# A change to a kernel

A Trainium2 kernel in Tile for eight cores. Each change is traced through the code before it is run; then its result is given, and at the end why.

## The reference

~~~python
import numpy as np
import jax
import jax.numpy as jnp
def _softmax(x, axis=-1):
    return jax.nn.softmax(x, axis=axis)
def _gelu(x):
    return jax.nn.gelu(x, approximate=True)
def _silu(x):
    return jax.nn.silu(x)
def _sigmoid(x):
    return jax.nn.sigmoid(x)
def _layernorm(x, axis=-1, eps=1e-05):
    m = jnp.mean(x, axis=axis, keepdims=True)
    v = jnp.var(x, axis=axis, keepdims=True)
    return (x - m) / jnp.sqrt(v + eps)
def _scatter_add(tgt, idx, src, axis=0):
    return tgt.at[idx].add(src)
def _segment_sum(src, seg, n):
    return jax.ops.segment_sum(src, seg, n)
kernel_name = 'mk_seq_postln_d1_jaxref_r4_c38f5d'
def setup_float32(seed: int=0):
    np.random.seed(seed)
    _w = jnp.asarray
    def _L0_attn_setup():
        import jax, jax.numpy as jnp
        import numpy as np
        import math
        B, L, E, H, K = (4, 256, 256, 16, 64)
        D = E // H
        def _attend(q, in_proj_weight, in_proj_bias, out_w, out_b, rel_pe):
            b, l, e = q.shape
            h, d = (H, D)
            qkv = q @ in_proj_weight.T + in_proj_bias
            qh, kh, vh = jnp.split(qkv, 3, axis=-1)
            qh = qh.reshape(b, l, h, d).transpose(0, 2, 1, 3)
            kh = kh.reshape(b, l, h, d).transpose(0, 2, 1, 3)
            vh = vh.reshape(b, l, h, d).transpose(0, 2, 1, 3)
            qh = qh / math.sqrt(d)
            scores = jnp.einsum('bhid,bhjd->bhij', qh, kh)
            pos = jnp.arange(l)
            rel = jnp.clip(pos[None, :] - pos[:, None], -K, K) + K
            bias_r = jnp.einsum('bhid,rd->bhir', qh, rel_pe)
            bias = jnp.take_along_axis(bias_r, jnp.broadcast_to(rel[None, None], (b, h, l, l)), axis=-1)
            attn = jax.nn.softmax(scores + bias, axis=-1)
            out = jnp.einsum('bhij,bhjd->bhid', attn, vh)
            out = out.transpose(0, 2, 1, 3).reshape(b, l, e)
            return out @ out_w.T + out_b
        key = jax.random.key(0)
        ks = jax.random.split(key, 4)
        s = 1.0 / math.sqrt(E)
        return {'q': jax.random.normal(ks[0], (B, L, E), dtype=jnp.float32), 'in_proj_weight': jax.random.normal(ks[1], (3 * E, E), dtype=jnp.float32) * s, 'in_proj_bias': jnp.zeros((3 * E,), dtype=jnp.float32), 'out_w': jax.random.normal(ks[2], (E, E), dtype=jnp.float32) * s, 'out_b': jnp.zeros((E,), dtype=jnp.float32), 'rel_pe': jax.random.normal(ks[3], (2 * K + 1, D), dtype=jnp.float32) * (1.0 / math.sqrt(D))}
    _L0_attn_in = _L0_attn_setup()
    def _L0_ffn_setup():
        import jax, jax.numpy as jnp
        import numpy as np
        def _binarize(w):
            alpha = jax.lax.stop_gradient(jnp.mean(jnp.abs(w), axis=1, keepdims=True))
            bw = alpha * jnp.sign(w)
            return w + jax.lax.stop_gradient(bw - w)
        key = jax.random.key(0)
        k1, k2, k3, k4, k5 = jax.random.split(key, 5)
        D, H = (256, 1024)
        x = jax.random.normal(k1, (64, 196, D), dtype=jnp.float32)
        w1 = jax.random.normal(k2, (H, D), dtype=jnp.float32) * 0.02
        b1 = jax.random.normal(k3, (H,), dtype=jnp.float32) * 0.02
        w2 = jax.random.normal(k4, (D, H), dtype=jnp.float32) * 0.02
        b2 = jax.random.normal(k5, (D,), dtype=jnp.float32) * 0.02
        return {'x': x, 'w1': w1, 'b1': b1, 'w2': w2, 'b2': b2}
    _L0_ffn_in = _L0_ffn_setup()
    _d = {'L0_attn_q': _L0_attn_in['q'], 'L0_attn_in_proj_weight': _L0_attn_in['in_proj_weight'], 'L0_attn_in_proj_bias': _L0_attn_in['in_proj_bias'], 'L0_attn_out_w': _L0_attn_in['out_w'], 'L0_attn_out_b': _L0_attn_in['out_b'], 'L0_attn_rel_pe': _L0_attn_in['rel_pe'], 'L0_ffn_w1': _L0_ffn_in['w1'], 'L0_ffn_b1': _L0_ffn_in['b1'], 'L0_ffn_w2': _L0_ffn_in['w2'], 'L0_ffn_b2': _L0_ffn_in['b2']}
    _x0 = _d['L0_attn_q']
    _d['L0_attn_q'] = jax.random.normal(jax.random.fold_in(jax.random.key(0), 1), (8, 1024, 256), dtype=_x0.dtype)
    del _x0
    return _d
def reference_float32(L0_attn_q, L0_attn_in_proj_weight, L0_attn_in_proj_bias, L0_attn_out_w, L0_attn_out_b, L0_attn_rel_pe, L0_ffn_w1, L0_ffn_b1, L0_ffn_w2, L0_ffn_b2):
    def _L0_attn_ref(q, in_proj_weight, in_proj_bias, out_w, out_b, rel_pe):
        import jax, jax.numpy as jnp
        import numpy as np
        import math
        B, L, E, H, K = (4, 256, 256, 16, 64)
        D = E // H
        def _attend(q, in_proj_weight, in_proj_bias, out_w, out_b, rel_pe):
            b, l, e = q.shape
            h, d = (H, D)
            qkv = q @ in_proj_weight.T + in_proj_bias
            qh, kh, vh = jnp.split(qkv, 3, axis=-1)
            qh = qh.reshape(b, l, h, d).transpose(0, 2, 1, 3)
            kh = kh.reshape(b, l, h, d).transpose(0, 2, 1, 3)
            vh = vh.reshape(b, l, h, d).transpose(0, 2, 1, 3)
            qh = qh / math.sqrt(d)
            scores = jnp.einsum('bhid,bhjd->bhij', qh, kh)
            pos = jnp.arange(l)
            rel = jnp.clip(pos[None, :] - pos[:, None], -K, K) + K
            bias_r = jnp.einsum('bhid,rd->bhir', qh, rel_pe)
            bias = jnp.take_along_axis(bias_r, jnp.broadcast_to(rel[None, None], (b, h, l, l)), axis=-1)
            attn = jax.nn.softmax(scores + bias, axis=-1)
            out = jnp.einsum('bhij,bhjd->bhid', attn, vh)
            out = out.transpose(0, 2, 1, 3).reshape(b, l, e)
            return out @ out_w.T + out_b
        return _attend(q, in_proj_weight, in_proj_bias, out_w, out_b, rel_pe)
    def _L0_ffn_ref(x, w1, b1, w2, b2):
        import jax, jax.numpy as jnp
        import numpy as np
        def _binarize(w):
            alpha = jax.lax.stop_gradient(jnp.mean(jnp.abs(w), axis=1, keepdims=True))
            bw = alpha * jnp.sign(w)
            return w + jax.lax.stop_gradient(bw - w)
        bw1 = _binarize(w1)
        h = jnp.einsum('bsd,hd->bsh', x, bw1) + b1
        h = jax.nn.gelu(h, approximate=False)
        bw2 = _binarize(w2)
        out = jnp.einsum('bsh,dh->bsd', h, bw2) + b2
        return out
    x = L0_attn_q
    x = _layernorm(x + _L0_attn_ref(x, L0_attn_in_proj_weight, L0_attn_in_proj_bias, L0_attn_out_w, L0_attn_out_b, L0_attn_rel_pe), axis=-1)
    x = _layernorm(x + _L0_ffn_ref(x, L0_ffn_w1, L0_ffn_b1, L0_ffn_w2, L0_ffn_b2), axis=-1)
    return x
_drawn_inputs = setup_float32
def setup_float32(seed=0):
    import zlib
    import numpy as np
    out = dict(_drawn_inputs(seed))
    spreads = {'L0_attn_in_proj_bias': (0.0, 0.1), 'L0_attn_out_b': (0.0, 0.1)}
    factors = {'L0_attn_rel_pe': 5.861, 'L0_ffn_b1': 8.0, 'L0_ffn_b2': 2.923}
    for name, (base, spread) in spreads.items():
        noise = np.random.default_rng([zlib.crc32(name.encode()), seed]).standard_normal(out[name].shape)
        drawn = base * np.exp(spread * noise) if base else spread * noise
        out[name] = jnp.asarray(drawn.astype(out[name].dtype))
    for name, factor in factors.items():
        out[name] = (out[name] * factor).astype(out[name].dtype)
    return out
def setup_inputs():
    return {k: jnp.asarray(v).astype(jnp.bfloat16) for k, v in setup_float32(0).items()}
def reference(**inputs):
    out = reference_float32(**{k: v.astype(jnp.float32) for k, v in inputs.items()})
    return jax.tree.map(lambda v: v.astype(jnp.bfloat16), out)
~~~

## The kernel

This version passes the check below.

~~~python
from concourse import bass, mybir
BF = mybir.dt.bfloat16
F32 = mybir.dt.float32
ACT = mybir.ActivationFunctionType
ALU = mybir.AluOpType
AX = mybir.AxisListType
ET = mybir.EngineType
CH = [(0, 256), (256, 256), (512, 256), (768, 128), (896, 128)]
NCH = len(CH)
EPS = 1e-5
SHIFT = 32.0
DLO, DHI = 1e-20, 1e30
FW = 32
LAG = 3
def input_shard_spec():
    return {"L0_attn_q": (("core_a", "core_b", "hbm"), None, None)}
def kernel(tc, ins, outs):
    nc = tc.nc
    out = outs[0]
    x_d = ins["L0_attn_q"]
    from contextlib import ExitStack
    with ExitStack() as ctx:
        cst = ctx.enter_context(tc.tile_pool(name="cst", bufs=1))
        wrk = ctx.enter_context(tc.tile_pool(name="wrk", bufs=2))
        ppool = ctx.enter_context(tc.tile_pool(name="pp", bufs=12))
        ps = ctx.enter_context(tc.tile_pool(name="ps", bufs=3, space=bass.MemoryType.PSUM))
        pso = ctx.enter_context(tc.tile_pool(name="pso", bufs=1, space=bass.MemoryType.PSUM))
        ctx.enter_context(tc.manual_schedule(engines={ET.PE, ET.Activation, ET.DVE, ET.Pool, ET.SP}))
        def S(dt=F32, shape=(128, 2, 512)):
            return ps.tile(list(shape), dt, tag="S", name="S")
        def MI(dt=F32, shape=(128, 512)):
            return pso.tile(list(shape), dt, tag="MI", name="MI")
        xn_t = cst.tile([128, 8, 256], BF, name="xn_t")
        xr = x_d[:, :, :].rearrange("o (t p) e -> p (o t) e", p=128)
        win = cst.tile([128, 6, 256], BF, name="win")
        wr = ins["L0_attn_in_proj_weight"][:, :].rearrange("(t p) e -> p t e", p=128)
        bin_d = ins["L0_attn_in_proj_bias"]
        pe_d = ins["L0_attn_rel_pe"]
        binq = cst.tile([128, 6], BF, name="binq")
        pe2 = cst.tile([2, 8, 16], BF, name="pe2")
        pe_n = cst.tile([128, 16], BF, name="pe_n")
        bv = cst.tile([128, 256], BF, name="bv")
        wo_n = cst.tile([128, 2, 256], BF, name="wo_n")
        w1_n = wrk.tile([128, 8, 256], BF, tag="tA", name="w1_n", bufs=1)
        w2_n = wrk.tile([128, 2, 1024], BF, tag="tB", name="w2_n", bufs=1)
        b1 = cst.tile([128, 8], BF, name="b1")
        b2 = cst.tile([128, 256], BF, name="b2")
        wo_p = cst.tile([128, 2, 16, 32], BF, name="wo_p")
        nc.sync.dma_start(out=xn_t[:, 0:4, :], in_=xr[:, 0:4, :])
        nc.scalar.dma_start(out=win[:, 0:3:2, :], in_=wr[:, 0:3:2, :])
        nc.gpsimd.dma_start(out=binq[:], in_=bin_d[:].rearrange("(t p) -> p t", p=128), allow_slow_non_contiguous=True)
        nc.scalar.dma_start(out=pe2[:], in_=pe_d[0:129:128, :].unsqueeze(1).to_broadcast([2, 8, 16]))
        nc.sync.dma_start(out=xn_t[:, 4:8, :], in_=xr[:, 4:8, :])
        nc.scalar.dma_start(out=win[:, 4:6, :], in_=wr[:, 4:6, :])
        nc.sync.dma_start(out=pe_n[:], in_=pe_d[0:128, :])
        nc.sync.dma_start(out=bv[:], in_=bin_d[512:768].partition_broadcast(128))
        nc.sync.dma_start(out=win[:, 1:4:2, :], in_=wr[:, 1:4:2, :])
        zt = cst.tile([128, 512], BF, name="zt")
        nc.vector.memset(zt[:], 0.0)
        ident = cst.tile([128, 128], BF, name="ident")
        nc.gpsimd.memset(ident[:], 0.0)
        nc.gpsimd.affine_select(out=ident[:], in_=ident[:], pattern=[[-1, 128]], compare_op=ALU.not_equal,
                                fill=1.0, base=0, channel_multiplier=1)
        hm = cst.tile([128, 8], F32, name="hm")
        nc.gpsimd.memset(hm[:], 1.0)
        nc.gpsimd.affine_select(out=hm[:], in_=hm[:], pattern=[[-16, 8]], compare_op=ALU.is_ge,
                                fill=0.0, base=0, channel_multiplier=1)
        nc.gpsimd.affine_select(out=hm[:], in_=hm[:], pattern=[[16, 8]], compare_op=ALU.is_ge,
                                fill=0.0, base=15, channel_multiplier=-1)
        vaug = cst.tile([128, 8, 16, 32], BF, name="vaug")
        nc.vector.memset(vaug[:], 0.0)
        nc.vector.memset(vaug[:, :, :, 16:17], 1.0)
        m8 = cst.tile([128, 32, 8], BF, name="m8")
        nc.gpsimd.memset(m8[:], 1.0)
        nc.gpsimd.affine_select(out=m8[:], in_=m8[:], pattern=[[0, 32], [-16, 8]], compare_op=ALU.is_ge,
                                fill=0.0, base=0, channel_multiplier=1)
        nc.gpsimd.affine_select(out=m8[:], in_=m8[:], pattern=[[0, 32], [16, 8]], compare_op=ALU.is_ge,
                                fill=0.0, base=15, channel_multiplier=-1)
        halfc = cst.tile([128, 2], F32, name="halfc")
        nc.gpsimd.memset(halfc[:], -0.5)
        nc.gpsimd.memset(wo_p[:], 0.0)
        nc.sync.dma_start(out=wo_n[:], in_=ins["L0_attn_out_w"][:, :].rearrange("(t p) e -> p t e", p=128))
        nc.gpsimd.tensor_copy(out=wo_p[:, :, :, 0:16], in_=wo_n[:].rearrange("p t (h d) -> p t h d", d=16))
        warm = MI()
        for _ in range(8):
            nc.tensor.matmul(warm[:], lhsT=zt[:, 0:128], rhs=zt[:], start=True, stop=True)
        winT = cst.tile([128, 2, 768], BF, name="winT")
        winT4 = winT[:].rearrange("p k (t j) -> p k t j", j=128)
        xT = cst.tile([128, 2, 1024], BF, name="xT")
        qT = [cst.tile([128, 1024], BF, name=f"qT{h}") for h in range(2)]
        kT = [[cst.tile([128, 1024], BF, name=f"kT{h}_{v}") for v in range(3)] for h in range(2)]
        wt = cst.tile([128, 376], BF, name="wt")
        pepad = cst.tile([16, 392], BF, name="pepad")
        kb = cst.tile([128, 2, 3], F32, name="kb")
        qbs, qbds, onorm = {}, {}, {}
        def tr_win(ts, t_, ev, base=0):
            for k in range(2):
                for n, t in enumerate(ts):
                    o = base + (k * 2 + n) * 128
                    nc.tensor.transpose(t_[:, o:o + 128], win[:, t, k * 128:(k + 1) * 128], ident[:])
            d = ts[1] - ts[0]
            ev(out=winT4[:, :, ts[0]:ts[1] + 1:d, :], in_=t_[:, base:base + 512].rearrange("p (k n j) -> p k n j", k=2, n=2))
        def tr_x(th, ev):
            t_ = S(BF, (128, 2048))
            for k in range(2):
                for n in range(4):
                    o = k * 512 + n * 128
                    nc.tensor.transpose(t_[:, o:o + 128], xn_t[:, th * 4 + n, k * 128:(k + 1) * 128], ident[:])
            ev(out=xT[:, :, th * 512:(th + 1) * 512], in_=t_[:, 0:1024].rearrange("p (k i) -> p k i", k=2))
        def proj(t, sl, dst):
            for k in range(2):
                nc.tensor.matmul(dst, lhsT=winT[:, k, t * 128:(t + 1) * 128], rhs=xT[:, k, sl], start=(k == 0), stop=(k == 1))
        qd = ctx.enter_context(tc.tile_pool(name="dr", bufs=1, space=bass.MemoryType.DRAM)).tile([2, 2, 128, 512], BF, name="qd")
        def mkq(h, i0, n, bank=MI):
            q_ = bank()
            proj(h, slice(i0, i0 + n), q_[:, 0:n])
            nc.vector.tensor_scalar(out=qT[h][:, i0:i0 + n], in0=q_[:, 0:n], scalar1=binq[:, h:h + 1], scalar2=0.25, op0=ALU.add, op1=ALU.mult)
            nc.sync.dma_start(out=qd[h, i0 // 512, :, i0 % 512:i0 % 512 + n], in_=qT[h][:, i0:i0 + n])
        def mkqbd(c, h, gs=range(8)):
            i0, w = CH[c]
            if (c, h) not in qbds:
                qbds[(c, h)] = wrk.tile([128, 8, 256], BF, tag="qbd", name="qbd", bufs=3)
            q_ = qbds[(c, h)]
            for g in gs:
                nc.vector.tensor_scalar(out=q_[:, g, 0:w], in0=qT[h][:, i0:i0 + w], scalar1=hm[:, g:g + 1], scalar2=None, op0=ALU.mult)
        def qb_load(c, h):
            i0, w = CH[c]
            qb = qbs[(c, h)] = wrk.tile([128, 8, 256], BF, tag="qb", name="qb", bufs=3)
            for r in range(8):
                nc.sync.dma_start(out=qb[16 * r:16 * r + 16, :, 0:w],
                                  in_=qd[h, i0 // 512, :, i0 % 512:i0 % 512 + w].rearrange("(g d) i -> d g i", d=16))
        def qb_mask(c, h, part):
            w = CH[c][1]
            m8b = m8[:].rearrange("p a b -> p (a b)")[:, 0:w].unsqueeze(1).to_broadcast([128, 4, w])
            sl = qbs[(c, h)][:, 4 * part:4 * part + 4, 0:w]
            nc.vector.tensor_tensor(out=sl, in0=sl, in1=m8b, op=ALU.mult)
        def O_bank(dt=F32, shape=(128, 512)):
            return pso.tile(list(shape), dt, tag="O", name="O")
        t_ = S(BF, (128, 2048))
        tr_win((0, 2), t_, nc.scalar.copy)
        tr_x(0, nc.vector.tensor_copy)
        e_ = MI()
        nc.tensor.matmul(e_[:, 0:2], lhsT=pe2[:].rearrange("p h d -> p (h d)"), rhs=ident[0:2, 0:2], start=True, stop=True)
        edge = cst.tile([128, 2], F32, name="edge")
        nc.vector.tensor_copy(out=edge[:], in_=e_[:, 0:2])
        nc.vector.tensor_copy(out=kb[:, :, 0], in_=binq[:, 2:4])
        nc.vector.tensor_scalar(out=kb[:, 0, 2:3], in0=kb[:, 0, 0:1], scalar1=edge[:, 1:2], scalar2=None, op0=ALU.add)
        mkq(0, 0, 256)
        k_ = O_bank()
        proj(2, slice(0, 512), k_[:])
        nc.scalar.activation(out=kT[0][2][:, 0:512], in_=k_[:], func=ACT.Identity, bias=kb[:, 0, 2:3], scale=1.0)
        mkqbd(0, 0)
        nc.vector.tensor_scalar(out=kT[0][0][:, 0:512], in0=k_[:], scalar1=kb[:, 0, 0:1], scalar2=None, op0=ALU.add)
        tr_x(1, nc.scalar.copy)
        woT = cst.tile([128, 4, 256], BF, name="woT")
        w1T = cst.tile([128, 2, 1024], BF, name="w1T")
        w2T = cst.tile([128, 8, 256], BF, name="w2T")
        al1 = cst.tile([128, 8], F32, name="al1")
        al2 = cst.tile([128, 2], F32, name="al2")
        b1f = cst.tile([128, 8], F32, name="b1f")
        sg1 = wrk.tile([128, 8, 256], BF, tag="tC", name="sg1", bufs=1)
        sg2 = wrk.tile([128, 2, 1024], BF, tag="tD", name="sg2", bufs=1)
        def mkv(tp, bank=MI):
            p_ = bank()
            for b in range(2):
                for k in range(2):
                    nc.tensor.matmul(p_[:, b * 256:(b + 1) * 256], lhsT=xT[:, k, (2 * tp + b) * 128:(2 * tp + b + 1) * 128],
                                     rhs=winT[:, k, 512:768], start=(k == 0), stop=(k == 1))
            nc.vector.tensor_tensor(out=vaug[:, 2 * tp:2 * tp + 2, :, 0:16],
                                    in0=p_[:].rearrange("p (b h d) -> p b h d", b=2, d=16),
                                    in1=bv[:].rearrange("p (h d) -> p h d", d=16).unsqueeze(1).to_broadcast([128, 2, 16, 16]), op=ALU.add)
        def mkwt(bank=MI):
            t_ = bank(BF, (128, 1024))
            nc.tensor.transpose(t_[0:16, 0:128], pe_n[:], ident[:])
            nc.vector.tensor_copy(out=pepad[:, 128:256], in_=t_[0:16, 0:128])
            nc.vector.tensor_copy(out=pepad[:, 0:128], in_=edge[0:16, 0:1].to_broadcast([16, 128]))
            nc.vector.tensor_copy(out=pepad[:, 256:392], in_=edge[0:16, 1:2].to_broadcast([16, 136]))
            for r in range(8):
                nc.sync.dma_start(out=wt[16 * r:16 * r + 16, :], in_=pepad[:, 8 - r:8 - r + 376])
            late_loads()
        def late_loads():
            nc.sync.dma_start(out=wo_p[:, :, 0, 16:17], in_=ins["L0_attn_out_b"][:].rearrange("(t p o) -> p t o", p=128, o=1),
                              allow_slow_non_contiguous=True)
            nc.sync.dma_start(out=w1_n[:], in_=ins["L0_ffn_w1"][:, :].rearrange("(t p) e -> p t e", p=128))
            nc.sync.dma_start(out=w2_n[:], in_=ins["L0_ffn_w2"][:, :].rearrange("(t p) e -> p t e", p=128))
            nc.sync.dma_start(out=b1[:], in_=ins["L0_ffn_b1"][:].rearrange("(t p) -> p t", p=128), allow_slow_non_contiguous=True)
            nc.sync.dma_start(out=b2[:], in_=ins["L0_ffn_b2"][:].partition_broadcast(128))
        def mktrw(ts):
            t_ = MI(BF, (128, 1024))
            tr_win(ts, t_, nc.vector.tensor_copy)
        def mkk(h, n, bank=MI):
            k_ = bank()
            sl = slice(n * 512, (n + 1) * 512)
            proj(2 + h, sl, k_[:])
            nc.vector.tensor_scalar(out=kT[h][0][:, sl], in0=k_[:], scalar1=kb[:, h, 0:1], scalar2=None, op0=ALU.add)
            for v in (2, 1):
                mkkv(h, v, sl)
        def mkkv(h, v, sl):
            nc.vector.tensor_scalar(out=kT[h][v][:, sl], in0=kT[h][0][:, sl], scalar1=edge[:, v - 1:v], scalar2=None, op0=ALU.add)
        def sign_of(dst, src):
            f = "p a b -> p (a b)"
            nc.vector.tensor_scalar(out=dst[:].rearrange(f), in0=src[:].rearrange(f), scalar1=3e38, scalar2=1.0, op0=ALU.mult, op1=ALU.min)
            nc.vector.tensor_scalar(out=dst[:].rearrange(f), in0=dst[:].rearrange(f), scalar1=-1.0, scalar2=None, op0=ALU.max)
        def prep_al1():
            nc.vector.tensor_reduce(out=al1[:], in_=w1_n[:], axis=AX.X, op=ALU.add, apply_absolute_value=True)
            nc.vector.tensor_scalar(out=al1[:], in0=al1[:], scalar1=1.0 / 256, scalar2=None, op0=ALU.mult)
            nc.vector.tensor_copy(out=b1f[:], in_=b1[:])
        def prep_al2():
            nc.vector.tensor_reduce(out=al2[:], in_=w2_n[:], axis=AX.X, op=ALU.add, apply_absolute_value=True)
            nc.vector.tensor_scalar(out=al2[:], in0=al2[:], scalar1=1.0 / 1024, scalar2=None, op0=ALU.mult)
        def scale_sg2():
            for t in range(2):
                nc.vector.tensor_scalar(out=sg2[:, t, :], in0=sg2[:, t, :], scalar1=al2[:, t:t + 1], scalar2=None, op0=ALU.mult)
        def mkwoT():
            t_ = MI(BF, (128, 1024))
            for q in range(4):
                for t in range(2):
                    nc.tensor.transpose(t_[:, (q * 2 + t) * 128:(q * 2 + t + 1) * 128],
                                        wo_p[:, t, 4 * q:4 * q + 4, :].rearrange("p a b -> p (a b)"), ident[:])
            nc.vector.tensor_copy(out=woT[:].rearrange("p q e -> p (q e)"), in_=t_[:])
        def mkw1T(k):
            t_ = MI(BF, (128, 1024))
            for m in range(8):
                nc.tensor.transpose(t_[:, m * 128:(m + 1) * 128], sg1[:, m, k * 128:(k + 1) * 128], ident[:])
            nc.vector.tensor_copy(out=w1T[:, k, :], in_=t_[:])
        def mkw2T(mh):
            t_ = MI(BF, (128, 1024))
            for m in range(4):
                for t in range(2):
                    nc.tensor.transpose(t_[:, (m * 2 + t) * 128:(m * 2 + t + 1) * 128],
                                        sg2[:, t, (mh * 4 + m) * 128:(mh * 4 + m + 1) * 128], ident[:])
            nc.vector.tensor_copy(out=w2T[:, mh * 4:mh * 4 + 4, :].rearrange("p m d -> p (m d)"), in_=t_[:])
        class Unit:
            pass
        def far_units(c, hf, parts):
            def mk(t):
                u = Unit()
                u.nb, u.n, u.segs, pos = 2, 0, [], []
                for jb, v, w0, w in parts:
                    u.segs.append((jb, w0, w, [(2 * (2 * t + b) + pp, b, u.n + pp * w) for b in range(2) for pp in range(2)]))
                    pos.append(u.n)
                    u.n += 2 * w
                def mm(s_):
                    for (jb, v, w0, w), o in zip(parts, pos):
                        for b in range(2):
                            rg = 2 * t + b
                            nc.tensor.matmul(s_[:, b, o:o + 2 * w], lhsT=kT[hf][v][32 * rg:32 * rg + 32, jb * 128:(jb + 1) * 128],
                                             rhs=qbds[(c, hf)][32 * rg:32 * rg + 32, 2 * rg:2 * rg + 2, w0:w0 + w], start=True, stop=True)
                u.mm = mm
                return u
            return [mk(0), mk(1)]
        def near_unit(c, hf, subs):
            u = Unit()
            u.nb, u.n = len(subs), 512
            u.segs = [(jb, s * 64, 64, [(h, b, h * 64) for h in range(8)]) for b, (jb, s, v) in enumerate(subs)]
            def mm(s_):
                for b, (jb, s, v) in enumerate(subs):
                    nc.tensor.matmul(s_[:, b, :], lhsT=kT[hf][v][:, jb * 128:(jb + 1) * 128],
                                     rhs=qbds[(c, hf)][:, :, s * 64:s * 64 + 64], start=True, stop=(v != 0))
                    if v == 0:
                        sv = s_[:, b, :].rearrange("p (h i) -> p h i", i=64)
                        for g in range(8):
                            o = jb * 128 - (CH[c][0] + s * 64 + 8 * g) + 184
                            nc.tensor.matmul(sv[:, :, 8 * g:8 * g + 8], lhsT=wt[:, o:o + 128],
                                             rhs=qbs[(c, hf)][:, :, s * 64 + 8 * g:s * 64 + 8 * g + 8], start=False, stop=(g == 7))
            u.mm = mm
            return u
        def entry(u, p_):
            return [(jb, w0, w, [(h, p_[:, b, o:o + w]) for h, b, o in hs]) for jb, w0, w, hs in u.segs]
        def run(u):
            s_ = S()
            u.mm(s_)
            p_ = ppool.tile([128, 2, 512], BF, tag="P", name="P")
            nc.scalar.activation(out=p_[:, 0:u.nb, 0:u.n], in_=s_[:, 0:u.nb, 0:u.n], func=ACT.Exp, bias=-SHIFT)
            return entry(u, p_)
        def plan(c, hf):
            i0, w = CH[c]
            near, far = [], []
            for jb in ((3, 2, 7, 6, 5, 4, 1, 0) if (c, hf) == (0, 0) else range(7, -1, -1)):
                vs = []
                for s in range(w // 64):
                    lo, hi = 128 * jb - (i0 + 64 * s + 63), 128 * jb + 127 - (i0 + 64 * s)
                    vs.append(1 if hi <= -64 else 2 if lo >= 64 else 0)
                s = 0
                while s < len(vs):
                    e = s
                    while e < len(vs) and vs[e] == vs[s]:
                        e += 1
                    if vs[s] and e - s > 1:
                        far.append((jb, vs[s], 64 * s, 64 * (e - s)))
                    else:
                        near += [(jb, k, vs[s]) for k in range(s, e)]
                    s = e
            if w == 128:
                far = [far[i:i + 2] for i in range(0, len(far), 2)]
            else:
                far = [[f] for f in far]
            far = [far_units(c, hf, f) for f in far]
            ns = [[near_unit(c, hf, near[i:i + 2])] for i in range(0, len(near), 2)]
            res = []
            lead = {(0, 0): 5, (1, 0): 3}.get((c, hf), 1)
            while far or ns:
                res += far[:1]
                far = far[1:]
                lead -= 1
                if lead <= 0 and ns:
                    res += ns[:1]
                    ns = ns[1:]
            return res
        class Acc:
            pass
        def av(acc, entry):
            for jb, w0, w, segs in entry:
                if acc.o is None:
                    acc.o = pso.tile([128, 2, 256], F32, tag="O", name="O")
                for h, ap in segs:
                    cg, qd = h % 4, h // 4
                    nc.tensor.matmul(acc.o[32 * cg:32 * cg + 32, qd, w0:w0 + w], lhsT=vaug[:, jb, acc.hf * 8 + h, :], rhs=ap,
                                     start=cg not in acc.started, stop=False, skip_group_check=True)
                    acc.started.add(cg)
        def osb_copy(acc):
            w = acc.w
            acc.osb = wrk.tile([128, 512], BF, tag="osb", name="osb")
            nc.vector.tensor_copy(out=acc.osb[:, 0:2 * w].rearrange("p (a b) -> p a b", a=2), in_=acc.o[:, :, 0:w])
        def norm_a(acc):
            n = 2 * acc.w
            acc.tp = wrk.tile([128, 512], BF, tag="tp", name="tp")
            nc.vector.transpose(out=acc.tp[:, 0:n], in_=acc.osb[:, 0:n])
            acc.rec = wrk.tile([128, 16], F32, tag="rec", name="rec")
            nc.vector.reciprocal(out=acc.rec[:, 0:n // 32], in_=acc.tp[:, 0:n].rearrange("p (k d) -> p k d", d=32)[:, :, 16])
        dall = cst.tile([128, 16 * 2 * NCH], F32, name="dall")
        dcols = {}
        def keep_den(acc):
            n = 2 * acc.w // 32
            o = dcols[(acc.c, acc.hf)] = max(dcols.values(), default=0)
            dcols[None] = o + n
            nc.vector.tensor_copy(out=dall[:, o:o + n], in_=acc.tp[:, 0:2 * acc.w].rearrange("p (k d) -> p k d", d=32)[:, :, 16])
        def norm_b(acc):
            n = 2 * acc.w
            tn = wrk.tile([128, 512], BF, tag="tn", name="tn")
            nc.vector.tensor_tensor(out=tn[:, 0:n].rearrange("p (k d) -> p k d", d=32),
                                    in0=acc.tp[:, 0:n].rearrange("p (k d) -> p k d", d=32),
                                    in1=acc.rec[:, 0:n // 32].unsqueeze(2).to_broadcast([128, n // 32, 32]), op=ALU.mult)
            on = wrk.tile([128, 512], BF, tag=f"on{acc.hf}", name=f"on{acc.hf}")
            nc.vector.transpose(out=on[:, 0:n], in_=tn[:, 0:n])
            onorm[(acc.c, acc.hf)] = on
        hpre = [cst.tile([128, 8, CH[c][1]], BF, name=f"hpre{c}") for c in range(NCH)]
        xb = [cst.tile([128, CH[c][1] // 128, 256], F32, name=f"xb{c}") for c in range(NCH)]
        fin = [cst.tile([128, CH[c][1] * 2 + (FW if c == NCH - 1 else 0)], BF, name=f"fin{c}") for c in range(NCH)]
        class Ln:
            def __init__(self, r, n):
                self.r, self.n = r, n
                st = wrk.tile([128, 2, 6], F32, tag="st", name="st")
                self.mv = wrk.tile([128, 2, 2], F32, tag="mv", name="mv", bufs=3)
                for t in range(n):
                    nc.vector.bn_stats(out=st[:, t, :], in_=r[:, t, :])
                for t in range(n):
                    nc.vector.bn_aggr(out=self.mv[:, t, :], in_=st[:, t, :])
                ve = wrk.tile([128, 2], F32, tag="ve", name="ve")
                self.rstd = wrk.tile([128, 2], F32, tag="rstd", name="rstd", bufs=3)
                nc.gpsimd.tensor_scalar(out=ve[:, 0:n], in0=self.mv[:, 0:n, 1], scalar1=EPS, scalar2=None, op0=ALU.add)
                nc.gpsimd.tensor_tensor(out=self.rstd[:, 0:n], in0=ve[:, 0:n], in1=halfc[:, 0:n], op=ALU.pow)
            def scale(self, dst):
                for t in range(self.n):
                    nc.vector.tensor_scalar(out=dst[:, t, :], in0=self.r[:, t, :], scalar1=self.mv[:, t, 0:1],
                                            scalar2=self.rstd[:, t:t + 1], op0=ALU.subtract, op1=ALU.mult)
        xns, xnTs, lns = {}, {}, {}
        yps = {}
        def post_y(c, qs=range(4), finish=True):
            i0, w = CH[c]
            nt = w // 128
            if c not in yps:
                yps[c] = MI()
            y_ = yps[c]
            for q in qs:
                for t in range(nt):
                    nc.tensor.matmul(y_[:, t * 256:(t + 1) * 256],
                                     lhsT=onorm[(c, q // 2)][:, (q % 2) * w + t * 128:(q % 2) * w + (t + 1) * 128], rhs=woT[:, q, :],
                                     start=(q == 0 and t == 0), stop=False, skip_group_check=True)
            if not finish:
                return
            r_ = wrk.tile([128, 2, 256], F32, tag="r", name="r")
            nc.vector.tensor_tensor(out=r_[:, 0:nt, :], in0=y_[:, 0:nt * 256].rearrange("p (t e) -> p t e", t=nt),
                                    in1=xn_t[:, i0 // 128:i0 // 128 + nt, :], op=ALU.add)
            lns[c] = Ln(r_, nt)
        def post_x(c, xb_too=True):
            nt = CH[c][1] // 128
            xn = xns[c] = wrk.tile([128, 2, 256], BF, tag="xn", name="xn")
            lns[c].scale(xn)
            if xb_too:
                post_xb(c)
        def post_xb(c):
            xn = xns[c]
            for t in range(CH[c][1] // 128):
                nc.gpsimd.tensor_tensor(out=xb[c][:, t, :], in0=xn[:, t, :], in1=b2[:], op=ALU.add)
        def post_t(c):
            w = CH[c][1]
            t_ = MI(BF, (128, 1024))
            for k in range(2):
                for t in range(w // 128):
                    o = k * w + t * 128
                    nc.tensor.transpose(t_[:, o:o + 128], xns[c][:, t, k * 128:(k + 1) * 128], ident[:])
            xnT = xnTs[c] = wrk.tile([128, 2, 256], BF, tag="xnT", name="xnT")
            nc.vector.tensor_copy(out=xnT[:, :, 0:w], in_=t_[:, 0:2 * w].rearrange("p (k i) -> p k i", k=2))
        def ffn1(c, m, dst):
            for k in range(2):
                nc.tensor.matmul(dst, lhsT=w1T[:, k, m * 128:(m + 1) * 128], rhs=xnTs[c][:, k, 0:CH[c][1]], start=(k == 0), stop=(k == 1))
        def ffn1_evac(c, m, src):
            nc.vector.tensor_scalar(out=hpre[c][:, m, :], in0=src, scalar1=al1[:, m:m + 1],
                                    scalar2=b1f[:, m:m + 1], op0=ALU.mult, op1=ALU.add)
        def post_f(c, mp):
            w = CH[c][1]
            n = 512 // w
            f_ = MI()
            for u in range(n):
                ffn1(c, n * mp + u, f_[:, u * w:(u + 1) * w])
            for u in range(n):
                ffn1_evac(c, n * mp + u, f_[:, u * w:(u + 1) * w])
        def gelu(c):
            nc.scalar.activation(out=hpre[c][:].rearrange("p a b -> p (a b)"), in_=hpre[c][:].rearrange("p a b -> p (a b)"), func=ACT.Gelu)
        def ffn2(c, t, bank=MI):
            y_ = bank()
            for m in range(8):
                nc.tensor.matmul(y_[:, 0:256], lhsT=hpre[c][:, m, t * 128:(t + 1) * 128], rhs=w2T[:, m, :], start=(m == 0), stop=(m == 7))
            r_ = wrk.tile([128, 1, 256], F32, tag="r2", name="r2", bufs=3)
            nc.vector.tensor_tensor(out=r_[:, 0, :], in0=y_[:, 0:256], in1=xb[c][:, t, :], op=ALU.add)
            lns[(c, t)] = Ln(r_, 1)
        def ln2(c, t):
            lns[(c, t)].scale(fin[c][:, t * 256:(t + 1) * 256].unsqueeze(1))
        every = [cst.tile([128, 8, CH[c][1] * 2 + (FW if c == NCH - 1 else 0)], BF, name=f"every{c}") for c in range(NCH)]
        def collective():
            return tc.collective(replica_groups=[list(range(8))], shared_outs=[e[:] for e in every], sems=NCH)
        fast = ctx.enter_context(ExitStack())
        cc = fast.enter_context(collective())
        def send(c, cc=cc):
            cc.remote_dma_broadcast_einops(every[c][:], fin[c][:], remote_sem=cc.sems[c], repeat="R p f -> S p R f")
        def store(c, cc=cc):
            i0, w = CH[c]
            cc.wait_inc(cc.sems[c], 16, acquire=[every[c][:]])
            for t in range(w // 128):
                tok = i0 + t * 128
                nc.sync.dma_start(out=out[:, tok:tok + 128, :].rearrange("r p e -> p r e"), in_=every[c][:, :, t * 256:(t + 1) * 256])
        def S1():
            return S(F32, (128, 512))
        def keep_warm(n, bank=None):
            w_ = (bank or S1)()
            for _ in range(n):
                nc.tensor.matmul(w_[:], lhsT=zt[:, 0:128], rhs=zt[:], start=True, stop=True)
        blocks = [(0, 0), (1, 0), (0, 1), (1, 1)] + [(c, hf) for c in range(2, NCH) for hf in range(2)]
        tasks = {}
        def at(b, s, *fs):
            tasks.setdefault((b, s), []).extend(fs)
        def L(f, *a):
            return lambda: f(*a)
        at(0, 0, L(mktrw, (4, 5))); at(0, 1, L(mkk, 0, 1, O_bank), L(qb_load, 0, 0))
        at(0, 2, L(mkv, 1)); at(0, 3, L(mkwt, O_bank)); at(0, 4, L(mkv, 3)); at(0, 5, L(mkv, 2, O_bank), L(mkkv, 0, 1, slice(0, 512)))
        at(0, 6, L(mkv, 0)); at(0, 7, L(mkq, 0, 256, 256, O_bank), L(qb_load, 1, 0))
        at(0, 8, L(qb_mask, 0, 0, 0)); at(0, 9, L(qb_mask, 0, 0, 1))
        at(0, 13, L(mkqbd, 1, 0, range(4))); at(0, 15, L(mkqbd, 1, 0, range(4, 8)))
        at(1, 0, L(mktrw, (1, 3)), L(qb_mask, 1, 0, 0)); at(1, 3, L(qb_mask, 1, 0, 1)); at(1, 2, L(mkq, 1, 0, 512)); at(1, 4, L(qb_load, 0, 1))
        at(1, 7, L(mkk, 1, 0)); at(1, 10, L(mkk, 1, 1)); at(1, 13, prep_al1)
        at(2, 0, L(mkq, 0, 512, 512)); at(2, 1, prep_al2); at(2, 7, L(mkq, 1, 512, 512)); at(2, 8, L(sign_of, sg1, w1_n)); at(2, 10, mkwoT)
        at(2, 13, L(mkw1T, 0)); at(2, 15, L(mkw1T, 1)); at(2, 16, L(sign_of, sg2, w2_n))
        at(3, 1, scale_sg2); at(3, 3, L(mkw2T, 0)); at(3, 10, L(mkw2T, 1))
        for b, (c, hf) in enumerate(blocks):
            small = CH[c][1] == 128
            if 1 <= b and b + 1 < len(blocks):
                c2, h2 = blocks[b + 1]
                if b > 1:
                    at(b, 0, L(qb_load, c2, h2))
                ms = (6, 7) if small else (14, 16)
                at(b, ms[0], L(qb_mask, c2, h2, 0)); at(b, ms[1], L(qb_mask, c2, h2, 1))
                ms = (2, 4) if small else (8, 11)
                at(b, ms[0], L(mkqbd, c2, h2, range(4))); at(b, ms[1], L(mkqbd, c2, h2, range(4, 8)))
        for c in (0, 1):
            b = 3 + c
            at(b, 7, L(post_y, c)); at(b, 10, L(post_x, c)); at(b, 13, L(post_t, c))
        for sl, c, mp in (((3, 15), 0, 0), ((4, 0), 0, 1), ((4, 3), 0, 2), ((4, 10), 0, 3), ((4, 15), 1, 0), ((5, 0), 1, 1), ((5, 7), 1, 2), ((5, 10), 1, 3)):
            at(*sl, L(post_f, c, mp))
        at(5, 12, L(gelu, 0), L(gelu, 1)); at(5, 14, L(keep_warm, 8, MI), L(ffn2, 0, 0)); at(5, 16, L(ffn2, 0, 1))
        at(6, 0, L(ln2, 0, 0), L(ffn2, 1, 0)); at(6, 4, L(ln2, 0, 1), L(send, 0), L(ln2, 1, 0)); at(8, 1, L(ffn2, 1, 1)); at(8, 3, L(ln2, 1, 1), L(send, 1))
        at(6, 7, L(post_y, 2)); at(7, 1, L(post_x, 2)); at(7, 3, L(post_t, 2))
        at(7, 4, L(post_f, 2, 0)); at(7, 7, L(post_f, 2, 1)); at(8, 0, L(post_f, 2, 2)); at(8, 4, L(post_f, 2, 3))
        at(7, 7, L(store, 0)); at(9, 6, L(store, 1))
        at(8, 6, L(post_y, 3)); at(9, 1, L(post_x, 3)); at(9, 3, L(post_t, 3)); at(9, 4, L(post_f, 3, 0)); at(9, 6, L(post_f, 3, 1))
        pend = []
        prev = None
        for b, (c, hf) in enumerate(blocks):
            acc = Acc()
            acc.c, acc.hf, acc.w, acc.o, acc.started = c, hf, CH[c][1], None, set()
            j = 0
            for group in plan(c, hf):
                for u in group:
                    pend.append((run(u), acc))
                slots = range(j, j + len(group))
                j += len(group)
                while len(pend) > LAG and pend[0][1] is prev:
                    av(prev, pend.pop(0)[0])
                    if not (pend and pend[0][1] is prev):
                        osb_copy(prev)
                for sl in slots:
                    for f in tasks.pop((b, sl), ()):
                        f()
                    if b > 0 and sl == 3:
                        norm_a(prev)
                    if b > 0 and sl == 5:
                        norm_b(prev)
                        keep_den(prev)
                lag = (12 if j <= 8 else 6 if j < 13 else LAG) if b == 0 else LAG
                while len(pend) > lag:
                    av(acc, pend.pop(0)[0])
            prev = acc
        assert not tasks, tasks
        def slow_path():
            for c, hf in blocks:
                w = CH[c][1]
                yps.pop(c, None)
                qbds.pop((c, hf))
                qb_load(c, hf)
                qb_mask(c, hf, 0)
                qb_mask(c, hf, 1)
                mkqbd(c, hf)
                units = [u for g in plan(c, hf) for u in g]
                mx = [wrk.tile([128, 4, 256], F32, tag=g, name="mx", bufs=1) for g in ("tC", "tD")]
                for m_ in mx:
                    nc.vector.memset(m_[:], -3e38)
                for u in units:
                    s_ = S()
                    u.mm(s_)
                    sc = wrk.tile([128, 2, 512], F32, tag="tA", name="sc", bufs=1)
                    rd = wrk.tile([128, 2, 512], F32, tag="tB", name="rd", bufs=1)
                    nc.vector.memset(sc[:], 0.0)
                    nc.vector.tensor_copy(out=sc[:, 0:u.nb, 0:u.n], in_=s_[:, 0:u.nb, 0:u.n])
                    nc.gpsimd.partition_all_reduce(rd[:].rearrange("p a b -> p (a b)"), sc[:].rearrange("p a b -> p (a b)"), 128,
                                                   bass.bass_isa.ReduceOp.max)
                    for jb, w0, n, hs in u.segs:
                        for h, b, o in hs:
                            nc.vector.tensor_tensor(out=mx[h // 4][:, h % 4, w0:w0 + n], in0=mx[h // 4][:, h % 4, w0:w0 + n], in1=rd[:, b, o:o + n], op=ALU.max)
                acc = Acc()
                acc.c, acc.hf, acc.w, acc.o, acc.started = c, hf, w, None, set()
                for u in units:
                    s_ = S()
                    u.mm(s_)
                    sc = wrk.tile([128, 2, 512], F32, tag="tA", name="sc", bufs=1)
                    for jb, w0, n, hs in u.segs:
                        for h, b, o in hs:
                            nc.vector.tensor_tensor(out=sc[:, b, o:o + n], in0=s_[:, b, o:o + n], in1=mx[h // 4][:, h % 4, w0:w0 + n], op=ALU.subtract)
                    p_ = ppool.tile([128, 2, 512], BF, tag="P", name="P")
                    nc.scalar.activation(out=p_[:, 0:u.nb, 0:u.n], in_=sc[:, 0:u.nb, 0:u.n], func=ACT.Exp)
                    av(acc, entry(u, p_))
                osb_copy(acc)
                norm_a(acc)
                norm_b(acc)
                if hf == 1:
                    post_y(c)
                    post_x(c)
                    post_t(c)
                    for mp in range(8 * w // 512):
                        post_f(c, mp)
                    gelu(c)
                    for t in range(w // 128):
                        ffn2(c, t)
                        ln2(c, t)
            with collective() as cs:
                for c in range(NCH):
                    send(c, cs)
                for c in range(NCH):
                    store(c, cs)
        lastc = NCH - 1
        for e, a in pend:
            av(a, e)
        gelu(2)
        gelu(3)
        osb_copy(a)
        norm_a(a)
        norm_b(a)
        post_y(lastc, (0, 1), False)
        keep_warm(8)
        post_y(lastc, (2, 3))
        ffn2(2, 0, S1)
        post_x(lastc, False)
        post_t(lastc)
        ffn2(2, 1, S1)
        post_xb(lastc)
        fa, fb = S1(), MI()
        for m in range(4):
            ffn1(lastc, m, fa[:, m * 128:(m + 1) * 128])
        for m in range(4):
            ffn1(lastc, 4 + m, fb[:, m * 128:(m + 1) * 128])
        for m in range(4):
            nc.scalar.activation(out=hpre[lastc][:, m, :], in_=fa[:, m * 128:(m + 1) * 128], func=ACT.Gelu, bias=b1f[:, m:m + 1], scale=al1[:, m:m + 1])
        ln2(2, 0)
        ln2(2, 1)
        send(2)
        for m in range(4):
            ffn1_evac(lastc, 4 + m, fb[:, m * 128:(m + 1) * 128])
        nc.scalar.activation(out=hpre[lastc][:, 4:8, :], in_=hpre[lastc][:, 4:8, :], func=ACT.Gelu)
        ffn2(3, 0, S1)
        ffn2(lastc, 0, S1)
        ln2(3, 0)
        send(3)
        keep_den(a)
        nd = dcols[None]
        fl = cst.tile([128, 4], F32, name="fl")
        nc.vector.memset(fin[lastc][:, 256:256 + FW], 0.0)
        nc.vector.tensor_reduce(out=fl[:, 0:1], in_=dall[:, 0:nd], axis=AX.X, op=ALU.max)
        nc.vector.tensor_reduce(out=fl[:, 1:2], in_=dall[:, 0:nd], axis=AX.X, op=ALU.min)
        nc.vector.tensor_scalar(out=fl[:, 2:3], in0=fl[:, 0:1], scalar1=DHI, scalar2=None, op0=ALU.is_gt)
        nc.vector.tensor_scalar(out=fl[:, 3:4], in0=fl[:, 1:2], scalar1=DLO, scalar2=None, op0=ALU.is_lt)
        nc.vector.tensor_tensor(out=fin[lastc][:, 256:257], in0=fl[:, 2:3], in1=fl[:, 3:4], op=ALU.add)
        ln2(lastc, 0)
        send(lastc)
        store(2)
        store(3)
        store(lastc)
        g1 = cst.tile([128, 1], BF, name="g1")
        nc.vector.tensor_reduce(out=g1[:], in_=every[lastc][:, :, 256], axis=AX.X, op=ALU.max)
        g_ = MI()
        nc.tensor.matmul(g_[0:1, 0:1], lhsT=g1[:], rhs=vaug[:, 0, 0, 16:17], start=True, stop=True)
        gi = cst.tile([1, 1], mybir.dt.int32, name="gi")
        nc.vector.tensor_copy(out=gi[:], in_=g_[0:1, 0:1])
        fast.close()
        flag = nc.values_load(gi[0:1, 0:1], min_val=0, max_val=256)
        with tc.If(flag != 0):
            slow_path()
~~~

## The check

Each version is built for the chip and then run in the instruction-level simulator with its race detector on. The run must end, and the outputs must be finite and agree with the reference within bounds. A version can fail by a data race, a semaphore race, a deadlock, NaN or inf, wrong values, a read of memory that it has not written, or a refusal by the build. The simulator fills memory that was never written with NaN and refuses most reads of bytes that still belong to an earlier tile. Tile gives a tile its slot at its first write; tiles of one tag take their slots in the order in which the code first writes them, while other ready work may be reordered; a deadlock over slots is found when the kernel is built.

## Change 1, to the kernel above

~~~diff
--- before.py
+++ after.py
@@ -136,6 +136,14 @@
             nc.vector.tensor_tensor(out=sl, in0=sl, in1=m8b, op=ALU.mult)
         def O_bank(dt=F32, shape=(128, 512)):
             return pso.tile(list(shape), dt, tag="O", name="O")
+        def mkwt(bank=MI):
+            t_ = bank(BF, (128, 1024))
+            nc.tensor.transpose(t_[0:16, 0:128], pe_n[:], ident[:])
+            nc.vector.tensor_copy(out=pepad[:, 128:256], in_=t_[0:16, 0:128])
+            nc.vector.tensor_copy(out=pepad[:, 0:128], in_=edge[0:16, 0:1].to_broadcast([16, 128]))
+            nc.vector.tensor_copy(out=pepad[:, 256:392], in_=edge[0:16, 1:2].to_broadcast([16, 136]))
+            for r in range(8):
+                nc.gpsimd.dma_start(out=wt[16 * r:16 * r + 16, :], in_=pepad[:, 8 - r:8 - r + 376])
         t_ = S(BF, (128, 2048))
         tr_win((0, 2), t_, nc.scalar.copy)
         tr_x(0, nc.vector.tensor_copy)
@@ -152,6 +160,7 @@
         mkqbd(0, 0)
         nc.vector.tensor_scalar(out=kT[0][0][:, 0:512], in0=k_[:], scalar1=kb[:, 0, 0:1], scalar2=None, op0=ALU.add)
         tr_x(1, nc.scalar.copy)
+        mkwt()
         woT = cst.tile([128, 4, 256], BF, name="woT")
         w1T = cst.tile([128, 2, 1024], BF, name="w1T")
         w2T = cst.tile([128, 8, 256], BF, name="w2T")
@@ -169,15 +178,6 @@
             nc.vector.tensor_tensor(out=vaug[:, 2 * tp:2 * tp + 2, :, 0:16],
                                     in0=p_[:].rearrange("p (b h d) -> p b h d", b=2, d=16),
                                     in1=bv[:].rearrange("p (h d) -> p h d", d=16).unsqueeze(1).to_broadcast([128, 2, 16, 16]), op=ALU.add)
-        def mkwt(bank=MI):
-            t_ = bank(BF, (128, 1024))
-            nc.tensor.transpose(t_[0:16, 0:128], pe_n[:], ident[:])
-            nc.vector.tensor_copy(out=pepad[:, 128:256], in_=t_[0:16, 0:128])
-            nc.vector.tensor_copy(out=pepad[:, 0:128], in_=edge[0:16, 0:1].to_broadcast([16, 128]))
-            nc.vector.tensor_copy(out=pepad[:, 256:392], in_=edge[0:16, 1:2].to_broadcast([16, 136]))
-            for r in range(8):
-                nc.sync.dma_start(out=wt[16 * r:16 * r + 16, :], in_=pepad[:, 8 - r:8 - r + 376])
-            late_loads()
         def late_loads():
             nc.sync.dma_start(out=wo_p[:, :, 0, 16:17], in_=ins["L0_attn_out_b"][:].rearrange("(t p o) -> p t o", p=128, o=1),
                               allow_slow_non_contiguous=True)
@@ -201,13 +201,15 @@
             f = "p a b -> p (a b)"
             nc.vector.tensor_scalar(out=dst[:].rearrange(f), in0=src[:].rearrange(f), scalar1=3e38, scalar2=1.0, op0=ALU.mult, op1=ALU.min)
             nc.vector.tensor_scalar(out=dst[:].rearrange(f), in0=dst[:].rearrange(f), scalar1=-1.0, scalar2=None, op0=ALU.max)
-        def prep_al1():
-            nc.vector.tensor_reduce(out=al1[:], in_=w1_n[:], axis=AX.X, op=ALU.add, apply_absolute_value=True)
-            nc.vector.tensor_scalar(out=al1[:], in0=al1[:], scalar1=1.0 / 256, scalar2=None, op0=ALU.mult)
-            nc.vector.tensor_copy(out=b1f[:], in_=b1[:])
-        def prep_al2():
-            nc.vector.tensor_reduce(out=al2[:], in_=w2_n[:], axis=AX.X, op=ALU.add, apply_absolute_value=True)
-            nc.vector.tensor_scalar(out=al2[:], in0=al2[:], scalar1=1.0 / 1024, scalar2=None, op0=ALU.mult)
+        def prep_al1(i):
+            sl = slice(2 * i, 2 * i + 2)
+            nc.vector.tensor_reduce(out=al1[:, sl], in_=w1_n[:, sl, :], axis=AX.X, op=ALU.add, apply_absolute_value=True)
+            if i == 3:
+                nc.vector.tensor_scalar(out=al1[:], in0=al1[:], scalar1=1.0 / 256, scalar2=None, op0=ALU.mult)
+                nc.vector.tensor_copy(out=b1f[:], in_=b1[:])
+        def prep_al2(t):
+            nc.vector.tensor_reduce(out=al2[:, t:t + 1], in_=w2_n[:, t, :], axis=AX.X, op=ALU.add, apply_absolute_value=True)
+            nc.vector.tensor_scalar(out=al2[:, t:t + 1], in0=al2[:, t:t + 1], scalar1=1.0 / 1024, scalar2=None, op0=ALU.mult)
         def scale_sg2():
             for t in range(2):
                 nc.vector.tensor_scalar(out=sg2[:, t, :], in0=sg2[:, t, :], scalar1=al2[:, t:t + 1], scalar2=None, op0=ALU.mult)
@@ -298,7 +300,7 @@
             far = [far_units(c, hf, f) for f in far]
             ns = [[near_unit(c, hf, near[i:i + 2])] for i in range(0, len(near), 2)]
             res = []
-            lead = {(0, 0): 5, (1, 0): 3}.get((c, hf), 1)
+            lead = {(0, 0): 4, (1, 0): 3}.get((c, hf), 1)
             while far or ns:
                 res += far[:1]
                 far = far[1:]
@@ -453,15 +455,15 @@
         def L(f, *a):
             return lambda: f(*a)
         at(0, 0, L(mktrw, (4, 5))); at(0, 1, L(mkk, 0, 1, O_bank), L(qb_load, 0, 0))
-        at(0, 2, L(mkv, 1)); at(0, 3, L(mkwt, O_bank)); at(0, 4, L(mkv, 3)); at(0, 5, L(mkv, 2, O_bank), L(mkkv, 0, 1, slice(0, 512)))
+        at(0, 2, L(mkv, 1)); at(0, 3, late_loads); at(0, 4, L(mkv, 3)); at(0, 5, L(mkv, 2, O_bank), L(mkkv, 0, 1, slice(0, 512)))
         at(0, 6, L(mkv, 0)); at(0, 7, L(mkq, 0, 256, 256, O_bank), L(qb_load, 1, 0))
         at(0, 8, L(qb_mask, 0, 0, 0)); at(0, 9, L(qb_mask, 0, 0, 1))
         at(0, 13, L(mkqbd, 1, 0, range(4))); at(0, 15, L(mkqbd, 1, 0, range(4, 8)))
         at(1, 0, L(mktrw, (1, 3)), L(qb_mask, 1, 0, 0)); at(1, 3, L(qb_mask, 1, 0, 1)); at(1, 2, L(mkq, 1, 0, 512)); at(1, 4, L(qb_load, 0, 1))
-        at(1, 7, L(mkk, 1, 0)); at(1, 10, L(mkk, 1, 1)); at(1, 13, prep_al1)
-        at(2, 0, L(mkq, 0, 512, 512)); at(2, 1, prep_al2); at(2, 7, L(mkq, 1, 512, 512)); at(2, 8, L(sign_of, sg1, w1_n)); at(2, 10, mkwoT)
-        at(2, 13, L(mkw1T, 0)); at(2, 15, L(mkw1T, 1)); at(2, 16, L(sign_of, sg2, w2_n))
-        at(3, 1, scale_sg2); at(3, 3, L(mkw2T, 0)); at(3, 10, L(mkw2T, 1))
+        at(1, 7, L(mkk, 1, 0)); at(1, 10, L(mkk, 1, 1)); at(1, 12, L(prep_al1, 0)); at(1, 13, L(prep_al1, 1)); at(1, 15, L(prep_al2, 0))
+        at(2, 0, L(mkq, 0, 512, 512)); at(2, 7, L(mkq, 1, 512, 512)); at(2, 8, L(prep_al2, 1)); at(2, 9, L(prep_al1, 2)); at(2, 11, L(prep_al1, 3))
+        at(2, 10, mkwoT); at(2, 12, L(sign_of, sg1, w1_n)); at(2, 13, L(mkw1T, 0)); at(2, 15, L(mkw1T, 1))
+        at(3, 6, L(sign_of, sg2, w2_n)); at(3, 8, scale_sg2); at(3, 10, L(mkw2T, 0)); at(4, 3, L(mkw2T, 1))
         for b, (c, hf) in enumerate(blocks):
             small = CH[c][1] == 128
             if 1 <= b and b + 1 < len(blocks):
@@ -475,14 +477,14 @@
         for c in (0, 1):
             b = 3 + c
             at(b, 7, L(post_y, c)); at(b, 10, L(post_x, c)); at(b, 13, L(post_t, c))
-        for sl, c, mp in (((3, 15), 0, 0), ((4, 0), 0, 1), ((4, 3), 0, 2), ((4, 10), 0, 3), ((4, 15), 1, 0), ((5, 0), 1, 1), ((5, 7), 1, 2), ((5, 10), 1, 3)):
+        for sl, c, mp in (((3, 15), 0, 0), ((4, 0), 0, 1), ((4, 9), 0, 2), ((4, 12), 0, 3), ((4, 15), 1, 0), ((5, 0), 1, 1), ((5, 7), 1, 2), ((5, 10), 1, 3)):
             at(*sl, L(post_f, c, mp))
         at(5, 12, L(gelu, 0), L(gelu, 1)); at(5, 14, L(keep_warm, 8, MI), L(ffn2, 0, 0)); at(5, 16, L(ffn2, 0, 1))
-        at(6, 0, L(ln2, 0, 0), L(ffn2, 1, 0)); at(6, 4, L(ln2, 0, 1), L(send, 0), L(ln2, 1, 0)); at(8, 1, L(ffn2, 1, 1)); at(8, 3, L(ln2, 1, 1), L(send, 1))
-        at(6, 7, L(post_y, 2)); at(7, 1, L(post_x, 2)); at(7, 3, L(post_t, 2))
-        at(7, 4, L(post_f, 2, 0)); at(7, 7, L(post_f, 2, 1)); at(8, 0, L(post_f, 2, 2)); at(8, 4, L(post_f, 2, 3))
-        at(7, 7, L(store, 0)); at(9, 6, L(store, 1))
-        at(8, 6, L(post_y, 3)); at(9, 1, L(post_x, 3)); at(9, 3, L(post_t, 3)); at(9, 4, L(post_f, 3, 0)); at(9, 6, L(post_f, 3, 1))
+        at(6, 0, L(ln2, 0, 0), L(ffn2, 1, 0)); at(6, 6, L(ln2, 0, 1), L(send, 0)); at(6, 8, L(ln2, 1, 0))
+        at(7, 1, L(post_y, 2)); at(7, 3, L(ffn2, 1, 1)); at(7, 4, L(post_x, 2)); at(7, 6, L(post_t, 2)); at(7, 7, L(post_f, 2, 0))
+        at(7, 8, L(ln2, 1, 1), L(send, 1), L(store, 0))
+        at(8, 0, L(post_f, 2, 1)); at(8, 3, L(post_f, 2, 2)); at(8, 6, L(post_f, 2, 3))
+        at(9, 1, L(post_y, 3)); at(9, 3, L(post_x, 3)); at(9, 4, L(post_t, 3)); at(9, 6, L(post_f, 3, 0)); at(9, 7, L(post_f, 3, 1), L(store, 1))
         pend = []
         prev = None
         for b, (c, hf) in enumerate(blocks):
~~~

### Trace

1. Hunks in order.
   - `mkwt` moves above `t_ = S(...)`. Its eight `wt` DMAs go from `nc.sync` to `nc.gpsimd`, and it no longer calls `late_loads`. It touches the `MI` bank, `pepad` and `wt`.
   - `mkwt()` is called after `tr_x(1, ...)`, and the old definition is removed.
   - `prep_al1(i)` and `prep_al2(t)` become piecewise over `al1`, `al2`, `w1_n` and `w2_n`.
   - `lead` for `(0, 0)` goes from 5 to 4, which alters the unit order of block 0.
   - The task table for blocks 0 to 4 changes: `late_loads` at (0,3), and prep, sign and weight transposes moved.
   - `post_f` of chunk 0 moves to (4,9) and (4,12). Tasks of chunks 1 to 3 move over blocks 6 to 9.

2. Early `mkwt`: are its inputs written?
   - `pe_n` is loaded on sync near the start, and `ident` is built on Pool. `edge` is copied from `e_` before `mkq(0, 0, 256)`, and `pepad` and `wt` are allocated above.
   - The `MI` tag has one buffer. Its order is `warm`, `e_`, the `mkq` bank, then `t_` here, and each earlier tile has had its last reader by then.
   - The DMA source is `pepad[:, 8 - r:8 - r + 376]`. It is columns 8 to 384 for r=0 and 1 to 377 for r=7, inside 392. The three copies fill 0:128, 128:256 and 256:392.
   - The DMA is plain bf16 to bf16 between SBUF tiles. The Trainium skill's DMA page lists Pool-issued plain DMAs as an ordinary software-generated path. Tile places the semaphores, so `wt` is ordered before its readers. This closes.

3. `late_loads` at (0,3) is a plain function taking no arguments, called as `f()`. It writes `wo_p`, `w1_n`, `w2_n`, `b1` and `b2`. The first readers are at (1,12), (1,15), (2,10) and later. This closes.

4. Block 0 under `lead` = 4. For c=0, i0=0 and w=256, with jb order 3,2,7,6,5,4,1,0:
   - jb=3: lo is 321, 257, 193, 129, so all four are v=2 and the entry is far.
   - jb=2: lo is 193, 129, 65, 1, so a far entry of width 192 and near (2,3,0).
   - jb=7,6,5,4: all far.
   - jb=1: near (1,0,2), (1,1,0), (1,2,0), (1,3,0).
   - jb=0: near (0,0,0), (0,1,0), (0,2,0), (0,3,1).
   - This gives six far groups of two units and five near units. The first near unit is `[(2,3,0), (1,0,2)]`.
   - Old order with lead 5: far3 at slots 0-1, far2 2-3, far7 4-5, far6 6-7, far5 8-9, near0 at slot 10.
   - New order with lead 4: far3 0-1, far2 2-3, far7 4-5, far6 6-7, lead reaches 0, near0 at slot 8. Then far5 9-10, near1 11, far4 12-13, near2 14, near3 15, near4 16.

5. Does near0 still find its operands ready?
   - `kT[0][0]` columns 256:384 and `kT[0][2]` columns 128:256 are written before the blocks. `qbds[(0,0)]` is made by `mkqbd(0, 0)`, `wt` by step 2, and `qbs[(0,0)]` is loaded at slot 1.
   - The subunit (2,3,0) has v=0, so it adds `lhsT=wt[:, o:o + 128]` times `rhs=qbs[(c, hf)][:, :, s * 64 + 8 * g:...]`.
   - That operand must be masked, and the masks are `at(0, 8, L(qb_mask, 0, 0, 0)); at(0, 9, L(qb_mask, 0, 0, 1))`, both unchanged.
   - The loop runs `for u in group: pend.append((run(u), acc))` first, and only then the tasks of `slots`. At slot 8 near0's matmuls are therefore traced before the first mask. The second mask comes after the far5 group (slots 9-10).
   - In the old order both masks ran within the far5 group at slots 8-9, ahead of near0 at 10.

6. Is the missing mask harmless?
   - `qb_load` copies the same 16 q rows of each head into all eight 16-row groups. `m8` is 1 only where partition//16 equals i%8. `wt` holds in row group r the position table shifted by 8 - r.
   - The masked product picks the one shift that fits query i. The unmasked one sums all eight shifts over 128 contraction rows.
   - So for chunk 0, queries 192 to 255, keys 256 to 383, heads 0 to 7, the bias is a sum of eight table entries. For clipped distances (rel ≥ 64) it is exactly eight times the right bias.

7. Would anything order it properly, or report a race?
   - Tile takes dependencies from code order. near0 reads `qbs` after the load's write, and the mask's in-place write follows as a write after a read. All accesses are ordered and all bytes are written, so there is no race and no NaN from unwritten memory.

8. How large is the error?
   - `rel_pe` is scaled by 5.861 from 1/sqrt(256/16)=0.25, about 1.47 per element. The bias q·pe/4 over 16 elements then has a spread of about 1.5.
   - Times eight it is about 12 before the softmax, so the affected rows are dominated by wrong keys. That is 64 of 1024 tokens and half of the heads on every core.
   - Could the slow path rescue it? A denominator above 1e30 needs an exponent near 69, hence a score near 101. A four-sigma bias gives about 47, minus 32, so `flag` stays 0. The values are finite and wrong.

9. Remaining block 0 readers.
   - near1 at 11 follows both masks. near4 needs `kT[0][1]` columns 0:128, written at slot 5. far7 needs `mkk` at slot 1.
   - The first `av` comes after slot 8 (j=9, lag 6, nine pending), after the last `O_bank` use at slot 7. `vaug` for jb 3 and 2 was made at slot 2. The `pp` pool has 12 buffers and at most about nine are pending. No slot cycle appears.

10. Prep pieces: `al1` pairs 0 and 1 are in block 1, 2 and 3 at (2,9) and (2,11). The scale runs only at i=3, before `post_f` at (3,15). `al2` halves are done by (2,8), before `scale_sg2` at (3,8). `mkw2T` at (3,10) and (4,3) precedes `ffn2` at (5,14). These close.

11. Late slots exist: blocks 6 and 7 have 6 far and 3 near units (slots 0-8), and blocks 8 and 9 have 6 and 2 (0-7). `post_y(2)` at (7,1) follows `norm_b` at (6,5), and `post_y(3)` at (9,1) follows (8,5). Tags `mv` and `rstd` have three buffers, and no more than two or three results are live. `send(1)` follows both `ln2` of chunk 1. This closes.

12. Weighing: the only fault found is near0 of block 0 reading `qbs[(0,0)]` before `qb_mask`. It is certain on every schedule because code order fixes it. The forecast is finite wrong values for tokens 192 to 255 on each core.

Verdict before the run: it gives wrong values (chance of passing: 3 in 100).

### Result

The version gave wrong values.

~~~text
AssertionError: relative error 5.372234e-02 > 2e-2
assert 0.053722339243581205 < 0.02
~~~

## Trying a fix

Step 5 found it: relative error 5.372234e-02 against 2e-2 fits near0 at slot 8 multiplying `wt` by unmasked `qbs[(0, 0)]`, set off by `lead` 4. Both `qb_mask` calls must precede that group; slots 6 and 7 do, and the new unit order stays.

~~~diff
--- before.py
+++ after.py
@@ -458,5 +458,5 @@
         at(0, 2, L(mkv, 1)); at(0, 3, late_loads); at(0, 4, L(mkv, 3)); at(0, 5, L(mkv, 2, O_bank), L(mkkv, 0, 1, slice(0, 512)))
         at(0, 6, L(mkv, 0)); at(0, 7, L(mkq, 0, 256, 256, O_bank), L(qb_load, 1, 0))
-        at(0, 8, L(qb_mask, 0, 0, 0)); at(0, 9, L(qb_mask, 0, 0, 1))
+        at(0, 6, L(qb_mask, 0, 0, 0)); at(0, 7, L(qb_mask, 0, 0, 1))
         at(0, 13, L(mkqbd, 1, 0, range(4))); at(0, 15, L(mkqbd, 1, 0, range(4, 8)))
         at(1, 0, L(mktrw, (1, 3)), L(qb_mask, 1, 0, 0)); at(1, 3, L(qb_mask, 1, 0, 1)); at(1, 2, L(mkq, 1, 0, 512)); at(1, 4, L(qb_load, 0, 1))
~~~

Tasks of slots 6 and 7 are traced after the fourth far group and before near0, so every bias matmul of block 0 reads masked data. The masks follow `qb_load` at slot 1, and that load needs only the first `mkq` store, so the vector queue gains no cycle. No tile or buffer is added. Block 1 masks at slots 0 and 3 already precede its first near unit at slot 6. A second value fault behind this one is the remaining, small risk. Chance of passing: 94 in 100.

The patched version passed the check.

The pass confirms that the two masks cured the fault; the patched version was not run on a chip. Block 0's bias matmuls now read masked queries. `lead` stays 4, so nothing of the change is given up, except that the masks stand ahead of two more far units. Another place would be `at(0, 5, ...)`: the masks only have to follow the load at slot 1 and precede slot 8.

## Why change 1 failed

The block loop calls `run(u)` for a whole group before that group's tasks, and Tile takes dependencies from traced order. A task that prepares an operand that `run(u)` reads must therefore stand on a slot of an earlier group. Before the change the near unit stood on slot 10, behind the fifth far group and both masks. The traced program itself computes the wrong sum, so a chip would be harmed too (not run).

The trace in hindsight. Step 5 decided it, with the slot count of step 4; both recount correctly.

Step 6 is false in "For clipped distances (rel ≥ 64) it is exactly eight times". With jj the key's offset from 256, the eight terms are `pepad` columns 249-8g+jj to 256-8g+jj, all at the upper edge only when jj ≥ 8g+7. At distance 64 with i%8 = 0, jj is 8g and only one term is at the edge; a distance of at least 71 suffices for every query.

Step 8 is false in "Times eight it is about 12" as a general figure: 8 × 1.465 = 11.7 holds for pairs whose eight terms are all clipped, while eight distinct rows give about 2.83 × 1.465 = 4.1. Its "dominated by wrong keys" is a guess, not run.

The first result settles step 8's doubt: the slow path, which masks before its units, did not rescue the output. The patched version's pass bears out step 12, which found no other fault.

To carry over. When a change reorders the units of a software schedule, recount the slot of each unit against the fixed slots of the tasks that prepare its operands. Check also whether a slot's unit is traced before or after that slot's tasks.
